# A change to a kernel

A Trainium2 kernel in raw Bass for eight cores. Each change is traced through the code before it is run; then its result is given, and at the end why.

## The inputs

From the reference program:

~~~python
kernel_name = 'mk_prb_d1_jaxref_1024_7db675'
def setup_inputs(seed: int = 0):
    np.random.seed(seed)
    _w = jnp.asarray
    def _L0_attn_setup():
        import jax, jax.numpy as jnp
        import numpy as np
        D_MODEL = 1024
        N_HEADS = 16
        D_LATENT = 256
        HEAD_DIM = D_MODEL // N_HEADS
        def apply_rope(x):
            B, T, H, D = x.shape
            inv_freq = 1.0 / 10000.0 ** (jnp.arange(0, D, 2, dtype=jnp.float32) / D)
            t = jnp.arange(T, dtype=jnp.float32)
            freqs = t[:, None] * inv_freq[None, :]
            sin_f = jnp.sin(freqs)[None, :, None, :]
            cos_f = jnp.cos(freqs)[None, :, None, :]
            x1, x2 = jnp.split(x, 2, axis=-1)
            return jnp.concatenate([x1 * cos_f - x2 * sin_f, x1 * sin_f + x2 * cos_f], axis=-1)
        key = jax.random.key(seed)
        ks = jax.random.split(key, 10)
        B, T = (4, 4096)
        s = lambda fan_in: 1.0 / np.sqrt(fan_in)
        return {'x': jax.random.normal(ks[0], (B, T, D_MODEL), dtype=jnp.float32), 'Wq': jax.random.normal(ks[1], (D_MODEL, D_MODEL), dtype=jnp.float32) * s(D_MODEL), 'bq': jnp.zeros((D_MODEL,), jnp.float32), 'Wdown': jax.random.normal(ks[2], (D_MODEL, D_LATENT), dtype=jnp.float32) * s(D_MODEL), 'bdown': jnp.zeros((D_LATENT,), jnp.float32), 'Wup': jax.random.normal(ks[3], (D_LATENT, 2 * D_MODEL), dtype=jnp.float32) * s(D_LATENT), 'bup': jnp.zeros((2 * D_MODEL,), jnp.float32), 'Wout': jax.random.normal(ks[4], (D_MODEL, D_MODEL), dtype=jnp.float32) * s(D_MODEL), 'bout': jnp.zeros((D_MODEL,), jnp.float32)}
    _L0_attn_in = _L0_attn_setup()
    def _L0_ffn_setup():
        import jax, jax.numpy as jnp
        import numpy as np
        B, S, H, E = (2, 8192, 1024, 8)
        SCALE = 0.5
        key = jax.random.key(seed)
        k1, k2 = jax.random.split(key)
        x = jax.random.normal(k1, (B, S, H), dtype=jnp.float32)
        gate_w = jax.random.normal(k2, (E, H), dtype=jnp.float32) * 0.02
        coeff = SCALE * (1.0 + 0.05 * jnp.arange(E, dtype=jnp.float32))
        expert_w = coeff[:, None, None] * jnp.eye(H, dtype=jnp.float32)
        return {'x': x, 'gate_w': gate_w, 'expert_w': expert_w}
    _L0_ffn_in = _L0_ffn_setup()
    _d = {
        "L0_attn_x": _L0_attn_in["x"],
        "L0_attn_Wq": _L0_attn_in["Wq"],
        "L0_attn_bq": _L0_attn_in["bq"],
        "L0_attn_Wdown": _L0_attn_in["Wdown"],
        "L0_attn_bdown": _L0_attn_in["bdown"],
        "L0_attn_Wup": _L0_attn_in["Wup"],
        "L0_attn_bup": _L0_attn_in["bup"],
        "L0_attn_Wout": _L0_attn_in["Wout"],
        "L0_attn_bout": _L0_attn_in["bout"],
        "L0_ffn_gate_w": _L0_ffn_in["gate_w"],
        "L0_ffn_expert_w": _L0_ffn_in["expert_w"],
    }
    _x0 = _d["L0_attn_x"]
    _d["L0_attn_x"] = jax.random.normal(jax.random.fold_in(jax.random.key(seed), 1), (16, 4096, 1024), dtype=_x0.dtype)
    del _x0
    return _d
~~~

## The kernel

This version passes the check below. Parts that the changes do not touch are left out, as marked.

~~~python
import numpy as np
from contextlib import ExitStack
import concourse.bass as bass
import concourse.mybir as mybir
F32 = mybir.dt.float32
BF16 = mybir.dt.bfloat16
I32 = mybir.dt.int32
U32 = mybir.dt.uint32
AF = mybir.ActivationFunctionType
ALU = mybir.AluOpType
AX = mybir.AxisListType
D = 1024
TT = 256
BIG = float(2**30)
EPS = 1e-5
NOROW = 1000000.0
# ... lines 17 to 24 stand in the diff
        for name in ORDER:
            tile = k - 2 if name[0] == "W" else k
            if name[0] == "P":
# ... lines 28 to 32 left out
def build_core(NT):
    ntok = NT*TT
    NS = NT*2
    NB = NS + 7
    NQ = NT*4
    nc = bass.Bass("TRN2", target_bir_lowering=False)
    dram = lambda name, shape, dt, kind: nc.dram_tensor(name, shape, dt, kind=kind).ap()
# ... lines 40 to 49 left out
    ew_d = dram("ew", [8, D, D], F32, "ExternalInput")
    out_d = dram("out", [ntok, D], F32, "ExternalOutput")
    WeB_d = dram("WeB", [8, D, D], BF16, "Internal")
    WeT_d = dram("WeT", [8, 8, 128, D], BF16, "Internal")
# ... lines 54 to 57 left out
    E = ctx.enter_context
    sb = lambda name, shape, dt: E(nc.sbuf_tensor(name, shape, dt))
# ... lines 60 to 62 left out
    XN = [sb(f"XN{h}", [128, D], F32) for h in range(2)]
    HI = [sb(f"HI{h}", [128, D], BF16) for h in range(2)]
    LO = [sb(f"LO{h}", [128, D], BF16) for h in range(2)]
    iotaE = sb("iotaE", [128, 8], F32)
    iotaK = sb("iotaK", [128, NS], F32)
    iotaR = sb("iotaR", [128, 128], F32)
    iotaB = sb("iotaB", [128, NB], F32)
    tokv = sb("tokv", [128, NS], F32)
    itmp = sb("itmp", [128, 128], I32)
    Ltri = sb("Ltri", [128, 128], BF16)
    ones = sb("ones", [128, 128], BF16)
    m8 = sb("m8", [128, NS], F32)
    e8 = sb("e8", [128, NS], F32)
# ... lines 76 to 78 left out
    pos = sb("pos", [128, NS], F32)
    posi = sb("posi", [128, NS], I32)
    pbi = sb("pbi", [128, NS], I32)
    pbf = sb("pbf", [128, NS], F32)
    prf = sb("prf", [128, NS], F32)
    ebw = sb("ebw", [1, 8*NB], F32)
    ebf = sb("ebf", [1, NB], F32)
    ebi = sb("ebi", [1, NB], I32)
    tbl = sb("tbl", [128, NB], F32)
    tbn = sb("tbn", [128, NB], F32)
# ... lines 89 to 108 stand in the diff
    bqc = s1("bqc", [128, 8], F32)
    bkr = s1("bkr", [128, 8], F32)
    bk8 = s1("bk8", [128, 8], F32)
    bdc = s1("bdc", [128, 2], F32)
    BNS = s1("BNS", [128, 24], F32)
    MV = s1("MV", [128, 4], F32)
    RS = s1("RS", [128, 2], F32)
    LV = s1("LV", [128, 2], F32)
    warm = s1("warm", [128, 1], F32)
    NM = s1("NM", [128, 32], F32)
# ... lines 119 to 125 stand in the diff
    GW = Kx[1][0:8, 0:2048].bitcast(F32)
    GWh, GWl = Qx[1][0:8, 0:D], Qx[1][0:8, D:2*D]
    p1.close()
    WeS = [sb(f"WeS{kc}", [128, 8, D], BF16) for kc in range(8)]
    GTr = [sb(f"GTr{r}", [128, D], BF16) for r in range(3)]
    Gr = [HI[0], HI[1], LO[0], LO[1]] + [sb(f"Gr{r}", [128, D], BF16) for r in range(2)]
    Rr = [sb(f"Rr{r}", [128, D], F32) for r in range(NG)]
    ps = lambda name, shape, dt: E(nc.psum_tensor(name, shape, dt))
    SB = [ps(f"SB{r}", [128, 512], F32) for r in range(2)]
    AVB = ps("AVB", [128, 512], F32)
    DB = [ps(f"DB{r}", [128, 512], F32) for r in range(3)]
    PTB = ps("PTB", [128, 1024], BF16)
    TB = ps("TB", [128, 1024], BF16)
    U = unit_numbers(NT)
    sem = lambda name: E(nc.semaphore(name))
    s_c = sem("const_step"); s_id = sem("identity_done"); s_mk = sem("masks_done"); s_const = sem("const_done"); s_mkst = sem("mask_stored")
    s_wq = [sem(f"wq_loaded{j}") for j in range(4)]; s_wdn = sem("wdown_loaded"); s_wuk = sem("wupk_loaded"); s_wuv = sem("wupv_loaded")
    s_wo = sem("wout_loaded"); s_bias = sem("bias_loaded"); s_gf = sem("gate_loaded"); s_brow = sem("bout_rows_loaded"); s_bv = sem("v_bias_rows_loaded")
    s_bk8 = sem("bk8_done"); s_gt = sem("gate_split"); s_gtt = sem("gate_transposed"); s_gte = sem("gate_T_evacuated"); s_x = [sem(f"x_loaded{r}") for r in range(XR)]
    s_bn = sem("bn_done"); s_mv = sem("mean_var_done"); s_lv = sem("ln_var_done"); s_rs = sem("rstd_done"); s_xn = sem("xn_done"); s_xa = sem("x_plus_xn"); s_xs = sem("xsum_done")
    s_hi = sem("hi_done"); s_lo = sem("lo_done")
    s_his = [sem(f"hi_stored{h}") for h in range(2)]
    s_tt = sem("x_transposed"); s_tev = sem("xT_evacuated")
    s_dense = sem("dense_done"); s_df = [sem(f"dense_evacuated{b}") for b in range(3)]
    s_qmv = sem("q_odd_moved"); s_kmv = sem("k_odd_moved"); s_qmk = sem("q_mask_back"); s_kmk = sem("k_mask_back")
    s_vst = [sem(f"v_stored{h}") for h in range(2)]; s_v8 = [sem(f"v8_loaded{h}") for h in range(2)]
    s_smm = sem("scores_done"); s_max = sem("max_done"); s_sub = sem("max_subtracted"); s_exp = sem("exp_done")
    s_sum = sem("p_summed"); s_rd = sem("recip_done"); s_v0 = sem("v_zeros_done")
    s_scl = sem("p_scaled"); s_pt = sem("p_transposed"); s_ptev = sem("pT_evacuated")
    s_av = sem("av_done"); s_avev = sem("av_evacuated")
# ... lines 156 to 162 stand in the diff
    s_sc = [sem(f"rows_scattered{r}") for r in range(NG)]
    s_bt = sem("block_transposed"); s_btev = sem("block_T_evacuated"); s_bm = sem("block_mm"); s_badd = sem("block_added")
    block = E(nc.Block())
    def q_cols(b, grp):
# ... lines 167 to 177 stand in the diff
        g.memset(epsc[:, :], EPS)
        g.memset(Ltri[:, :], 1.0)
        g.iota(itmp[:, 0:128], pattern=[[1, 128]], base=0, channel_multiplier=0).then_inc(s_c, 1)
# ... lines 181 to 185 left out
        g.memset(ones[:, :], 1.0).then_inc(s_c, 1)
# ... lines 187 to 195 left out
        for kc in range(2):
            g.dma_start(WupK[:, kc*D:(kc+1)*D].rearrange("p (h d) -> p h d", d=64),
                        Wup_d.rearrange("(k p) (h u d) -> k p u h d", p=128, u=2, d=64)[kc, :, 0]).then_inc(s_wuk, 16)
        load_wq(2)
        load_wq(3)
        def lo(i, h):
            g.wait_ge(s_hi, 2*i + h + 1)
            if i:
                g.wait_ge(s_tt, 4*(i-1) + h + 3)
            g.tensor_tensor(LO[h][:, :], XN[h][:, :], HI[h][:, :], ALU.subtract).then_inc(s_lo, 1)
        def scale(n):
            g.wait_ge(s_rd, n + 1)
            p3 = Pb[n % 3][:, :].rearrange("p (g x) -> p g x", g=8)
            r3 = R4[:, (n % 4)*8:(n % 4)*8+8].unsqueeze(2).broadcast_to([128, 8, 64])
            g.tensor_tensor(p3, p3, r3, ALU.mult).then_inc(s_scl, 1)
        def x_sum(i, h):
            k = 2*i + h
            xs = X[i % XR][:, h*D:(h+1)*D]
            g.wait_ge(s_xn, k + 1)
            g.tensor_tensor(xs, xs, XN[h][:, :], ALU.add).then_inc(s_xa, 1)
            if k == 0:
# ... lines 217 to 222 stand in the diff
            for par in range(2):
                g.dma_start(WupV[:, kc*D+par*512:kc*D+par*512+512].rearrange("p (c d) -> p c d", d=64),
                            wup[kc, :, 1, par]).then_inc(s_wuv, 16)
# ... lines 226 to 230 left out
        g.dma_start(WoutS[:, :].rearrange("p (k f) -> p k f", k=8),
                    Wout_d.rearrange("(k p) f -> p k f", p=128)).then_inc(s_wo, 16)
        for h in range(2):
            x_sum(0, h)
        g.affine_select(out=Ltri[:, :], in_=Ltri[:, :], compare_op=ALU.is_gt, fill=0.0,
                        base=0, pattern=[[1, 128]], channel_multiplier=-1)
        g.tensor_copy(iotaR[:, :], itmp[:, 0:128])
        g.tensor_copy(iotaB[:, :], itmp[:, 0:NB])
        g.tensor_scalar(iotaK[:, :], itmp[:, 0:NS], 128.0, None, ALU.mult)
        g.tensor_scalar(iotaE[:, :], itmp[:, 0:8], -8.0, None, ALU.add).then_inc(s_c, 1)
        g.wait_ge(s_c, 3)
# ... lines 242 to 262 stand in the diff
                g.wait_ge(s_bt, j - NG + 1)
            g.indirect_dma_start(out=Gr[j % NG][:, :], out_offset=None, in_=xh_d,
                                 in_offset=bass.IndirectOffsetOnAxis(ap=idx[:, j:j+1], axis=0),
                                 bounds_check=bound, oob_is_err=False).then_inc(s_g[j % NG], 16)
        def gather_rows(j):
            if j >= NG:
                g.wait_ge(s_sc[j % NG], 16*(j//NG))
# ... lines 270 to 281 stand in the diff
            if i >= NT - XR:
                g.wait_ge(s_o1[i % XR], 32*(i//XR + 1))
        for j in range(NG - 2):
            gather_rows(j)
        for j in range(NB):
            if j + NG - 1 < NB:
                gather_hi(j + NG - 1)
            if j + NG - 2 < NB:
# ... lines 290 to 294 left out
        for r in range(NG):
            g.wait_ge(s_sc[r], 16*((NB - 1 - r)//NG + 1))
    @block.sync
    def sp(sy):
        def load_x(i):
            if i >= XR:
                sy.wait_ge(s_o1[i % XR], 32*(i//XR))
            sy.dma_start(X[i % XR][:, :].rearrange("p (h f) -> p h f", f=D),
                         x_d[i*TT:(i+1)*TT, :].rearrange("(h p) f -> p h f", p=128)).then_inc(s_x[i % XR], 16)
        def store_rows(i, h):
            u = U["W" + str(2*h + 1), i]
            sy.wait_ge(s_df[u % 3], u//3 + 1)
            u = U["W" + str(2*h), i]
            sy.wait_ge(s_df[u % 3], u//3 + 1)
            sy.dma_start(out_d[i*TT+h*128:i*TT+(h+1)*128, :],
                         X[i % XR][:, h*D:(h+1)*D]).then_inc(s_o1[i % XR], 16)
        def store_hi(i, h):
            sy.wait_ge(s_hi, 2*i + h + 1)
            sy.dma_start(xh_d[i*TT+h*128:i*TT+(h+1)*128, :], HI[h][:, :]).then_inc(s_his[h], 16)
        def transpose_we(m):
            e, c, r = m//8, m % 8, m % 4
            if m % 8 == 0:
                sy.wait_ge(s_web[e], 16)
            if m >= 4:
                sy.wait_ge(s_wst[r], 16*(m//4))
            sy.dma_start(WXS[r][:, :], WeB_d[e][:, c*128:(c+1)*128], transpose=True).then_inc(s_wx[r], 16)
        def store_we(m):
# ... lines 322 to 327 stand in the diff
        load_x(1)
        bv = bup_d.rearrange("(c o u d) -> u o c d", o=2, u=2, d=64)
        for par in range(2):
            sy.dma_start(bvB[:, par*512:par*512+512].rearrange("p (c d) -> p c d", d=64),
# ... lines 332 to 338 left out
        for r in range(2):
            sy.dma_start(Qx[r][64:68, 2048:4096], mk_d[0]).then_inc(s_mkst, 16)
            sy.dma_start(Kx[r][64:68, 2048:4096], mk_d[1]).then_inc(s_mkst, 16)
        done_x = 0
        for k in range(NT + 2):
# ... lines 344 to 350 stand in the diff
                    transpose_we(m)
# ... lines 352 to 362 stand in the diff
                for m in range(4*(k-3), 4*(k-3)+4):
                    transpose_we(m)
                    done_x = m + 1
            if k + 2 < NT:
                load_x(k + 2)
            if i < NT:
                b = i % 2
                for j in range(4):
                    u = U["Q" + str(j), i]
                    sy.wait_ge(s_df[u % 3], u//3 + 1)
# ... lines 373 to 378 stand in the diff
                    u = U["K" + str(j), i]
                    sy.wait_ge(s_df[u % 3], u//3 + 1)
                sy.dma_start(Kx[b][0:64, 2048:4096], Kx[b][64:128, 0:2048]).then_inc(s_kmv, 16)
                for h in range(2):
                    for j in range(2):
                        u = U["V" + str(2*h + j), i]
# ... lines 385 to 387 left out
                    sy.dma_start(v_d[b, h*128:(h+1)*128, :], VST[h][:, :]).then_inc(s_vst[h], 16)
                    if h == 0:
                        sy.wait_ge(s_kmv, 16*(i+1))
                        sy.dma_start(Kx[b][64:68, 0:2048], mk_d[1]).then_inc(s_kmk, 16)
                        if k + 1 < NT:
                            store_hi(k + 1, 1)
                    sy.wait_ge(s_vst[h], 16*(i+1))
                    if i >= 2:
                        sy.wait_ge(s_av, 4*(i-1))
                    for o in range(2):
# ... lines 398 to 411 stand in the diff
            if u >= 3:
                t.wait_ge(s_df[u % 3], u//3)
            return DB[u % 3]
        def transposes(i, j):
            h, low = TORD[j]//2, TORD[j] % 2
            if low:
# ... lines 418 to 422 left out
            src = LO[h] if low else HI[h]
            for c in range(8):
                last = t.transpose(TB[:, c*128:(c+1)*128], src[:, c*128:(c+1)*128], identb[:, :])
            last.then_inc(s_tt, 1)
        def q_unit(i, j):
            db = bank(U["Q" + str(j), i])
            if i == 0:
                t.wait_ge(s_wq[j], 16)
            for c in (2*j, 2*j + 1):
                for kc in range(8):
                    last = t.matmul(db[:, (c % 2)*TT:(c % 2)*TT+TT], WqS[:, kc*D+c*128:kc*D+(c+1)*128],
                                    xnT[i % 2][:, kc*TT:(kc+1)*TT], start=(kc == 0), stop=(kc == 7))
            last.then_inc(s_dense, 1)
        def lat_unit(i):
            db = bank(U["lat", i])
# ... lines 438 to 440 left out
            for c in range(2):
                for kc in range(8):
                    last = t.matmul(db[:, c*TT:(c+1)*TT], WdownS[:, kc*256+c*128:kc*256+(c+1)*128],
                                    xnT[i % 2][:, kc*TT:(kc+1)*TT], start=(kc == 0), stop=(kc == 7))
            last.then_inc(s_dense, 1)
        def gate_unit(i):
            db = bank(U["gate", i])
# ... lines 448 to 450 left out
            for h in range(2):
                for src, low in ((xnT[i % 2], 0), (loT, 1)):
                    for kc in range(8):
                        last = t.matmul(db[:, h*16:(h+1)*16], src[:, kc*TT+h*128:kc*TT+(h+1)*128],
                                        GT[:, kc*16:(kc+1)*16], start=(low == 0 and kc == 0), stop=(low == 1 and kc == 7))
            last.then_inc(s_dense, 1)
        def k_unit(i, j):
            db = bank(U["K" + str(j), i])
# ... lines 459 to 462 left out
            for c in (2*j, 2*j + 1):
                for kc in range(2):
                    last = t.matmul(db[:, (c % 2)*TT:(c % 2)*TT+TT], WupK[:, kc*D+c*128:kc*D+(c+1)*128],
                                    latT[:, kc*TT:(kc+1)*TT], start=(kc == 0), stop=(kc == 1))
            last.then_inc(s_dense, 1)
        def v_unit(i, j):
            db = bank(U["V" + str(j), i])
# ... lines 470 to 472 left out
            for kc in range(2):
                last = t.matmul(db[:, :], latT[:, kc*TT+h*128:kc*TT+(h+1)*128],
                                WupV[:, kc*D+par*512:kc*D+par*512+512], start=(kc == 0), stop=(kc == 1))
            last.then_inc(s_dense, 1)
        def w_unit(i, j):
            db = bank(U["W" + str(j), i])
# ... lines 479 to 482 left out
            for c in range(8):
                last = t.matmul(db[:, :], OST[i % 2][:, c*TT+h*128:c*TT+(h+1)*128],
                                WoutS[:, c*D+half*512:c*D+half*512+512], start=(c == 0), stop=(c == 7))
            last.then_inc(s_dense, 1)
        def scores(n):
# ... lines 488 to 495 left out
            for blk in range(4):
                for o in range(2):
                    for a2 in range(2):
                        grp = q*16 + blk*4 + a2*2 + o
                        last = t.matmul(SB[n % 2][a2*64:a2*64+64, blk*128+o*64:blk*128+o*64+64],
                                        q_cols(i % 2, grp), k_cols(i % 2, grp), start=True, stop=True)
            last.then_inc(s_smm, 1)
        def p_transposes(n):
            t.wait_ge(s_scl, n + 1)
# ... lines 505 to 508 left out
            for gg in range(4):
                last = t.transpose(PTB[:, gg*128:(gg+1)*128], Pb[n % 3][:, gg*128:(gg+1)*128], identb[:, :])
            last.then_inc(s_pt, 1)
        def av(n):
# ... lines 513 to 520 left out
            for blk in range(4):
                for a2 in range(2):
                    grp = q*8 + blk*2 + a2
                    for o in range(2):
                        v8 = V8[i % 2][o][:, grp*64:grp*64+64]
                        cols = blk*128 + a2*64 + o*32
                        for par in range(2):
                            last = t.matmul(AVB[par*64:par*64+64, cols:cols+32], v8,
# ... lines 529 to 539 stand in the diff
        t.wait_ge(s_gt, 2)
        for kc in range(8):
            for low, src in ((0, GWh), (1, GWl)):
                last = t.transpose(PTB[:, kc*16+low*8:kc*16+low*8+8], src[:, kc*128:(kc+1)*128], identb[0:8, 0:8])
        last.then_inc(s_gtt, 1)
        for k in range(NT + 2):
            p, w, nxt = k < NT, 0 <= k - 2 < NT, k + 1 < NT
            for s in range(8):
                n = 4*(k-1) + s//2
                if s % 2 == 0 and 0 <= n < NQ:
                    scores(n)
                if p and s == 0:
                    lat_unit(k)
                if p and s == 1:
                    q_unit(k, 1)
# ... lines 555 to 560 stand in the diff
                    v_unit(k, 1)
                if w and s == 4:
                    w_unit(k - 2, 0)
# ... lines 564 to 571 left out
                if s % 2 == 0 and 0 <= n - 1 < NQ:
                    p_transposes(n - 1)
                if s % 2 == 1 and 0 <= n - 1 < NQ:
# ... lines 575 to 583 left out
                    k_unit(k, 3)
                    v_unit(k, 0)
                if p and s == 5:
# ... lines 587 to 601 stand in the diff
            t.wait_ge(s_g[j % NG], 16*(j//NG + 1))
            if j >= 2:
                t.wait_ge(s_btev, j - 1)
            for c in range(8):
                last = t.transpose(TBS[j % 2][:, c*128:(c+1)*128], Gr[j % NG][:, c*128:(c+1)*128], identb[:, :])
            last.then_inc(s_bt, 1)
        t.wait_ge(s_idx, 1)
        t.wait_ge(s_ebi, 1)
        for u in (len(U) - 1, len(U) - 2, len(U) - 3):
# ... lines 611 to 618 left out
        for j in range(NB):
            reg = r_next
            e = t.snap(reg, donate=True, min_val=0, max_val=7)
            if j + 1 < NB:
# ... lines 623 to 625 left out
            if j < 8:
                t.wait_ge(s_we[j], 128)
# ... lines 628 to 631 left out
            for half in range(2):
                for kc in range(8):
                    w = WeS[kc][:, bass.ds(e, 1), half*512:half*512+512]
                    last = t.matmul(SETS[j % 3][half][:, :], GTr[j % 3][:, kc*128:(kc+1)*128], w,
                                    start=(kc == 0), stop=(kc == 7))
                    held.add(last.concise().split("R[")[1].split("]")[0])
                last.then_inc(s_bm, 1)
# ... lines 639 to 643 left out
    def act(a):
# ... lines 645 to 649 left out
        def rstd(i, h):
# ... lines 651 to 655 left out
            a.activation(RS[:, h:h+1], LV[:, h:h+1], AF.Exp, scale=-0.5).then_inc(s_rs, 1)
        def hi(i, h):
            a.wait_ge(s_xn, 2*i + h + 1)
            if i:
                a.wait_ge(s_tt, 4*(i-1) + h + 1)
                a.wait_ge(s_his[h], 16*i)
                a.wait_ge(s_lo, 2*(i-1) + h + 1)
            a.copy(HI[h][:, :], XN[h][:, :]).then_inc(s_hi, 1)
        def t_evac(i, j):
            h, low = TORD[j]//2, TORD[j] % 2
            a.wait_ge(s_tt, 4*i + j + 1)
            dst = loT if low else xnT[i % 2]
            a.copy(dst[:, :].rearrange("p (c x) -> p c x", x=TT)[:, :, h*128:(h+1)*128],
                   TB[:, :].rearrange("p (c x) -> p c x", x=128)).then_inc(s_tev, 1)
        def lat_evac(i):
            u = U["lat", i]
            a.wait_ge(s_dense, u + 1)
            if i == 0:
                a.wait_ge(s_bias, 64)
            for c in range(2):
                last = a.activation(latT[:, c*TT:(c+1)*TT], DB[u % 3][:, c*TT:(c+1)*TT], AF.Identity,
                                    bias=bdc[:, c:c+1])
            last.then_inc(s_df[u % 3], 1)
        def gate_evac(i):
            u = U["gate", i]
            a.wait_ge(s_dense, u + 1)
            a.copy(SC[:, 32*i:32*i+32], DB[u % 3][:, 0:32]).then_inc(s_df[u % 3], 1)
        def k_evac(i, j):
            u = U["K" + str(j), i]
            a.wait_ge(s_dense, u + 1)
            if i >= 2 and j == 0:
                a.wait_ge(s_smm, 4*(i-1))
# ... lines 688 to 690 left out
            for c in (2*j, 2*j + 1):
                last = a.activation(Kx[i % 2][:, c*TT:(c+1)*TT].rearrange("p (t g) -> p t g", t=4),
                                    DB[u % 3][:, (c % 2)*TT:(c % 2)*TT+TT].rearrange("p (g t) -> p t g", t=4),
                                    AF.Identity, bias=bk8[:, c:c+1], scale=0.125)
            last.then_inc(s_df[u % 3], 1)
        def av_evac(n):
            i, q = n//4, n % 4
            a.wait_ge(s_av, n + 1)
            if q == 0 and i >= 2:
                a.wait_ge(s_dense, U["W3", i-2] + 1)
# ... lines 701 to 708 left out
        def pt_evac(n):
            a.wait_ge(s_pt, n + 1)
            if n >= 2:
                a.wait_ge(s_av, n - 1)
# ... lines 713 to 723 left out
        for k in range(NT + 2):
            p = k < NT
            for s in range(8):
# ... lines 727 to 731 left out
                if s % 2 == 0 and 0 <= n < NQ:
# ... lines 733 to 735 left out
                if s % 2 == 0 and 0 <= n - 1 < NQ:
                    pt_evac(n - 1)
                if s % 2 == 1 and 0 <= n - 1 < NQ:
# ... lines 739 to 747 left out
                if k + 1 < NT and s in (2, 4):
                    hi(k + 1, s//2 - 1)
                if k + 1 < NT and s >= 4:
# ... lines 751 to 757 stand in the diff
                a.wait_ge(s_bm, 2*(j-2))
            a.copy(GTr[j % 3][:, :], TBS[j % 2][:, :]).then_inc(s_btev, 1)
    @block.vector
    def dve(v):
        def ln_stats(i, h):
            k = 2*i + h
            if h == 0:
                v.wait_ge(s_x[i % XR], 16*(i//XR + 1))
            xs = X[i % XR][:, h*D:(h+1)*D]
# ... lines 767 to 770 left out
        def ln_norm(i, h):
            k = 2*i + h
            xs = X[i % XR][:, h*D:(h+1)*D]
            v.wait_ge(s_rs, k + 1)
            if i:
                v.wait_ge(s_xa, 2*(i-1) + h + 1)
                v.wait_ge(s_hi, 2*(i-1) + h + 1)
                v.wait_ge(s_lo, 2*(i-1) + h + 1)
            v.tensor_scalar(XN[h][:, :], xs, MV[:, 2*h:2*h+1], RS[:, h:h+1],
                            ALU.subtract, ALU.mult).then_inc(s_xn, 1)
        def q_evac(i, j):
            u = U["Q" + str(j), i]
            v.wait_ge(s_dense, u + 1)
            if i >= 2 and j == 0:
                v.wait_ge(s_smm, 4*(i-1))
# ... lines 786 to 788 left out
            v.tensor_tensor(dst, src, bias, ALU.add).then_inc(s_df[u % 3], 1)
        def w_evac(i, j):
            u = U["W" + str(j), i]
            h, half = j//2, j % 2
            v.wait_ge(s_dense, u + 1)
            xs = X[i % XR][:, h*D+half*512:h*D+half*512+512]
            if j == 0:
                v.wait_ge(s_xs, 2*i + 2)
            v.tensor_tensor(xs, DB[u % 3][:, :], xs, ALU.add).then_inc(s_df[u % 3], 1)
        def row_max(n):
            v.wait_ge(s_smm, n + 1)
# ... lines 800 to 803 left out
            v.tensor_tensor(s3, s3, nm.unsqueeze(2).broadcast_to([128, 8, 64]), ALU.add).then_inc(s_sub, 1)
        def p_sum(n):
            v.wait_ge(s_exp, n + 1)
            if n >= 4:
                v.wait_ge(s_scl, n - 3)
            su = SU[:, (n % 4)*8:(n % 4)*8+8]
            v.tensor_reduce(su, Pb[n % 3][:, :].rearrange("p (g x) -> p g x", g=8), AX.X, ALU.add).then_inc(s_sum, 1)
            v.wait_ge(s_sum, n + 1)
            v.reciprocal(R4[:, (n % 4)*8:(n % 4)*8+8], su).then_inc(s_rd, 1)
        def v_evac(i, j):
            u = U["V" + str(j), i]
            h, par = j//2, j % 2
            v.wait_ge(s_dense, u + 1)
            if i and par == 0:
                v.wait_ge(s_vst[h], 16*i)
            if i == 0 and j == 0:
                v.wait_ge(s_bv, 32)
            v.tensor_tensor(VST[h][:, par*512:par*512+512], DB[u % 3][:, :], bvB[:, par*512:par*512+512],
                            ALU.add).then_inc(s_df[u % 3], 1)
        fA, fB = XN[0][:, 0:8*NS], XN[0][:, 512:512+8*NS]
        fC, fD = XN[1][:, 0:8*NS], XN[1][:, 512:512+8*NS]
        OH = HI[0][:, 0:8*NS]
        step = [0]
        def done(inst):
            inst.then_inc(s_so, 1)
            step[0] += 1
            v.wait_ge(s_so, step[0])
        def choose():
            u = U["gate", NT - 1]
            v.wait_ge(s_df[u % 3], u//3 + 1)
            v.wait_ge(s_hi, 2*NT)
            v.wait_ge(s_lo, 2*NT)
            v.wait_ge(s_tt, 4*NT)
            for h in range(2):
                v.wait_ge(s_his[h], 16*NT)
            se = lambda f: f.rearrange("p (s e) -> p s e", e=8)
            sc3 = SC[:, :].rearrange("p (s x) -> p s x", x=16)
            iE = iotaE[:, :].unsqueeze(1).broadcast_to([128, NS, 8])
            done(v.tensor_tensor(se(fA), sc3[:, :, 0:8], sc3[:, :, 8:16], ALU.add))
            done(v.tensor_reduce(m8[:, :], se(fA), AX.X, ALU.max))
            done(v.tensor_tensor(se(fB), se(fA), m8[:, :].unsqueeze(2).broadcast_to([128, NS, 8]), ALU.is_equal))
            done(v.tensor_tensor(se(fB), se(fB), iE, ALU.mult))
# ... lines 846 to 870 stand in the diff
            done(v.tensor_reduce(nb[:, :], es(b), AX.X, ALU.add))
            done(v.tensor_scalar(nb[:, :], nb[:, :], 1.0, None, ALU.max))
            done(v.tensor_copy(pfx[0][:, :], nb[:, :]))
            for r, k in enumerate((1, 2, 4)):
                src, dst = pfx[r % 2], pfx[(r + 1) % 2]
                v.tensor_copy(dst[:, 0:k], src[:, 0:k])
# ... lines 877 to 882 stand in the diff
            done(v.tensor_tensor(se(fB), se(fB), se(OH), ALU.mult))
            done(v.tensor_reduce(pos[:, :], se(fB), AX.X, ALU.add))
            done(v.tensor_copy(posi[:, :], pos[:, :]))
            done(v.tensor_scalar(pbi[:, :], posi[:, :], 7, None, ALU.logical_shift_right))
            done(v.tensor_copy(pbf[:, :], pbi[:, :]))
            done(v.scalar_tensor_tensor(prf[:, :], pbf[:, :], -128.0, pos[:, :], ALU.mult, ALU.add))
            eb3 = ebw[:, :].rearrange("p (j e) -> p j e", e=8)
            done(v.tensor_tensor(eb3, iotaB[0:1, :].unsqueeze(2).broadcast_to([1, NB, 8]),
# ... lines 891 to 909 stand in the diff
                v.memset(Gr[r][:, :], 0.0)
            v.memset(Gr[3][:, :], 0.0).then_inc(s_z, 1)
        for r in range(2):
            v.memset(V8[r][0][64:128, :], 0.0)
            last = v.memset(V8[r][1][0:64, :], 0.0)
        last.then_inc(s_v0, 1)
# ... lines 916 to 924 left out
        v.tensor_scalar(bk8[:, :], bkr[:, :], 0.125, None, ALU.mult).then_inc(s_bk8, 1)
        for k in range(NT + 2):
            p, w = k < NT, 0 <= k - 2 < NT
            for s in range(8):
                n = 4*(k-1) + s//2
                if s % 2 == 0 and 0 <= n < NQ:
                    row_max(n)
                if p and s < 4:
                    q_evac(k, s)
                if p and s in (4, 6):
                    v_evac(k, s - 3)
                if k + 1 < NT and s in (2, 4):
                    ln_norm(k + 1, s//2 - 1)
                if w and s in (5, 7):
                    w_evac(k - 2, s - 5)
                if s % 2 == 0 and 0 <= n < NQ:
                    p_sum(n)
                if p and s in (3, 5):
                    v_evac(k, s - 3)
                if k + 1 < NT and s in (1, 3):
# ... lines 945 to 959 stand in the diff
        for j in range(NB):
            v.wait_ge(s_r[j % NG], 16*(j//NG + 1))
            for half in range(2):
                v.wait_ge(s_bm, 2*j + half + 1)
                rs = Rr[j % NG][:, half*512:half*512+512]
                v.tensor_tensor(rs, SETS[j % 3][half][:, :], rs, ALU.add).then_inc(s_badd, 1)
# ... lines 966 to 998 left out
~~~

## The check

Each version is built for the chip and then run in the instruction-level simulator with its race detector on. The run must end, and the outputs must be finite and agree with the reference within bounds. A version can fail by a data race, a semaphore race, a deadlock, NaN or inf, wrong values, a read of memory that it has not written, or a refusal by the build. The simulator fills memory that was never written with NaN and refuses most reads of bytes that still belong to an earlier tile.

## Change 1, to the kernel above

~~~diff
--- before.py
+++ after.py
@@ -17,8 +17,8 @@
 XR = 5
 NG = 6
 TORD = (0, 2, 1, 3)
-ORDER = ("lat", "gate", "Q0", "Q1", "K0", "K1", "Q2", "K2", "Q3", "K3", "V0", "V1", "W0", "W1", "V2", "V3",
-         "W2", "W3", "PSP", "PST")
+ORDER = ("lat", "gate", "Q0", "Q1", "K0", "K1", "Q2", "K2", "PSP", "PST", "Q3", "K3", "V0", "V1", "W0", "W1",
+         "V2", "V3", "W2", "W3")
 def unit_numbers(NT):
     number = {}
     for k in range(NT + 2):
@@ -89,20 +89,27 @@
     idx = sb("idx", [128, NB], U32)
     p1 = ExitStack()
     s1 = lambda name, shape, dt: p1.enter_context(nc.sbuf_tensor(name, shape, dt))
+    xnT, Qx, Kx, V8 = [None]*2, [None]*2, [None]*2, [None]*2
+    LA, LB = (NT - 2) % 2, (NT - 1) % 2
+    WXS = [p1.enter_context(nc.sbuf_tensor(f"WXS{r}", [128, D], BF16, is_transpose_dest=True)) for r in range(4)]
+    loT = s1("loT", [128, 8*TT], BF16)
+    xnT[LA] = s1(f"xnT{LA}", [128, 8*TT], BF16)
     WqS = s1("WqS", [128, 8*D], BF16)
+    xnT[LB] = s1(f"xnT{LB}", [128, 8*TT], BF16)
     WdownS = s1("WdownS", [128, 8*256], BF16)
     WupK = s1("WupK", [128, 2*D], BF16)
     WupV = s1("WupV", [128, 2*D], BF16)
-    xnT = [s1(f"xnT{r}", [128, 8*TT], BF16) for r in range(2)]
-    loT = s1("loT", [128, 8*TT], BF16)
-    WXS = [p1.enter_context(nc.sbuf_tensor(f"WXS{r}", [128, D], BF16, is_transpose_dest=True)) for r in range(4)]
+    Qx[LA] = s1(f"Qx{LA}", [128, 4096], BF16)
+    Kx[LA] = s1(f"Kx{LA}", [128, 4096], BF16)
+    V8[LA] = [s1(f"V8{b}{LA}", [128, 32*64], BF16) for b in range(2)]
+    VST = [s1(f"VST{h}", [128, D], BF16) for h in range(2)]
+    bvB = s1("bvB", [128, D], F32)
+    Qx[LB] = s1(f"Qx{LB}", [128, 4096], BF16)
+    Kx[LB] = s1(f"Kx{LB}", [128, 4096], BF16)
+    WoutS = s1("WoutS", [128, 8*D], BF16)
+    V8[LB] = [s1(f"V8{b}{LB}", [128, 32*64], BF16) for b in range(2)]
+    OST = [s1(f"OST{r}", [128, 8*TT], BF16) for r in range(2)]
     latT = s1("latT", [128, 2*TT], BF16)
-    VST = [s1(f"VST{h}", [128, D], BF16) for h in range(2)]
-    Qx = [s1(f"Qx{r}", [128, 4096], BF16) for r in range(2)]
-    Kx = [s1(f"Kx{r}", [128, 4096], BF16) for r in range(2)]
-    V8 = [[s1(f"V8{b}{r}", [128, 32*64], BF16) for b in range(2)] for r in range(2)]
-    WoutS = s1("WoutS", [128, 8*D], BF16)
-    OST = [s1(f"OST{r}", [128, 8*TT], BF16) for r in range(2)]
     Pb = [s1(f"P{r}", [128, 512], BF16) for r in range(3)]
     PT = [s1(f"PT{r}", [128, 512], BF16) for r in range(2)]
     GT = s1("GT", [128, 128], BF16)
@@ -119,7 +126,6 @@
     SU = s1("SU", [128, 32], F32)
     R4 = s1("R4", [128, 32], F32)
     mkQ, mkK = OST[0][0:4, :], OST[1][0:4, :]
-    bvB = s1("bvB", [128, D], F32)
     boB = s1("boB", [128, D], F32)
     XO = {r: s1(f"X{r}", [128, 2*D], F32) for r in (2, 3, 4, 0, 1)}
     X = [XO[r] for r in range(XR)]
@@ -156,7 +162,7 @@
     s_o1 = [sem(f"rows_stored{r}") for r in range(XR)]
     s_web = [sem(f"we_cast{e}") for e in range(8)]; s_wx = [sem(f"we_transposed{r}") for r in range(4)]
     s_wst = [sem(f"we_stored{r}") for r in range(4)]
-    s_so = sem("sort_step"); s_oh = sem("onehot_done"); s_hot = sem("slot_onehots"); s_tbm = sem("table_mm")
+    s_so = sem("sort_step"); s_oh = sem("onehot_done"); s_hot = sem("numbers_of_slots"); s_rk = sem("rank_onehots"); s_he = sem("block_onehots"); s_tbm = sem("table_mm")
     s_idx = sem("table_done"); s_ebi = sem("block_experts_done"); s_z = sem("gather_rows_zeroed")
     s_we = [sem(f"we_loaded{e}") for e in range(8)]
     s_g = [sem(f"hi_gathered{r}") for r in range(NG)]; s_r = [sem(f"rows_gathered{r}") for r in range(NG)]
@@ -167,11 +173,12 @@
         return Qx[b][0:68, :].rearrange("p (x g) -> p g x", g=64)[:, grp]
     def k_cols(b, grp):
         return Kx[b][0:68, :].rearrange("p (o c t g) -> p g t o c", o=2, c=8, t=4)[:, grp]
-    HR = [HI[1][:, r*256:(r+1)*256].bitcast(F32) for r in range(4)]
-    HB = [(LO[0] if r < 2 else LO[1])[:, (r % 2)*2*NB:(r % 2 + 1)*2*NB].bitcast(F32) for r in range(4)]
-    def hot_slices(slot):
-        per = NS//8
-        return (max(0, slot - 1)*per, slot*per) if 1 <= slot <= 8 else (0, 0)
+    HR = [HI[1], LO[0]]
+    HB = [XN[r][:, :].bitcast(BF16)[:, 0:16*NB] for r in range(2)]
+    HE = [XN[r][:, :].bitcast(BF16)[:, 16*NB:24*NB] for r in range(2)]
+    NBAT = NS//8
+    def hot_batches(k, slot):
+        return range((slot - 1)*NBAT//4, slot*NBAT//4) if k == NT and 1 <= slot <= 4 else ()
     @block.gpsimd
     def pool(g):
         g.memset(identb[:, :], 0.0)
@@ -217,6 +224,8 @@
                 g.wait_ge(s_brow, 16)
             g.wait_ge(s_xa, k + 1)
             g.tensor_tensor(xs, xs, boB[:, :], ALU.add).then_inc(s_xs, 1)
+        def cast_we(e):
+            g.dma_start(WeB_d[e], ew_d[e]).then_inc(s_web[e], 16)
         lo(0, 0)
         lo(0, 1)
         for kc in range(2):
@@ -242,21 +251,6 @@
         g.iota(itmp[:, 0:NS], pattern=[[128, NS]], base=1, channel_multiplier=1).then_inc(s_c, 1)
         g.wait_ge(s_c, 4)
         g.tensor_copy(tokv[:, :], itmp[:, 0:NS]).then_inc(s_const, 1)
-        for k in range(NT + 2):
-            if 1 <= k <= 16 and k % 2 == 1 and k//2 < 8:
-                g.dma_start(WeB_d[k//2], ew_d[k//2]).then_inc(s_web[k//2], 16)
-            for s in range(8):
-                n = 4*(k-1) + s//2
-                if s % 2 == 0 and 0 <= n < NQ:
-                    scale(n)
-                if s == 0 and 1 <= k < NT:
-                    x_sum(k, 1)
-                if s == 6 and k + 1 < NT:
-                    x_sum(k + 1, 0)
-                if k + 1 < NT and s in (3, 5):
-                    lo(k + 1, (s - 3)//2)
-        for e in range((NT + 2)//2 if NT < 16 else 8, 8):
-            g.dma_start(WeB_d[e], ew_d[e]).then_inc(s_web[e], 16)
         bound = g.to_reg(ntok - 1)
         def gather_hi(j):
             if j >= NG:
@@ -270,12 +264,40 @@
             g.indirect_dma_start(out=Rr[j % NG][:, :], out_offset=None, in_=out_d,
                                  in_offset=bass.IndirectOffsetOnAxis(ap=idx[:, j:j+1], axis=0),
                                  bounds_check=bound, oob_is_err=False).then_inc(s_r[j % NG], 16)
-        g.wait_ge(s_idx, 1)
-        for h in range(2):
-            g.wait_ge(s_his[h], 16*NT)
-        g.wait_ge(s_z, 1)
-        for j in range(4):
-            gather_hi(j)
+        def first_gathers():
+            g.wait_ge(s_idx, 1)
+            for h in range(2):
+                g.wait_ge(s_his[h], 16*NT)
+            g.wait_ge(s_z, 1)
+            for j in range(4):
+                gather_hi(j)
+        def numbers(b):
+            g.wait_ge(s_he, b + 1)
+            he = HE[b % 2].rearrange("p (s j) -> p s j", s=8)
+            hb = HB[b % 2].rearrange("p (u s j) -> p u s j", u=2, s=8)
+            g.tensor_tensor(hb[:, 0], he, tokv[:, 0:1].unsqueeze(2).broadcast_to([128, 8, NB]), ALU.mult)
+            g.tensor_tensor(hb[:, 1], he, iotaR[:, b*8:b*8+8].unsqueeze(2).broadcast_to([128, 8, NB]),
+                            ALU.mult).then_inc(s_hot, 1)
+        for k in range(NT + 2):
+            if k % 2 == 1 and k <= min(15, NT - 3):
+                cast_we(k//2)
+            if k == NT - 2:
+                for e in range((min(15, NT - 3) + 1)//2, 8):
+                    cast_we(e)
+            for s in range(8):
+                n = 4*(k-1) + s//2
+                if s % 2 == 0 and 0 <= n < NQ:
+                    scale(n)
+                if s == 0 and 1 <= k < NT:
+                    x_sum(k, 1)
+                if s == 6 and k + 1 < NT:
+                    x_sum(k + 1, 0)
+                if k + 1 < NT and s in (3, 5):
+                    lo(k + 1, (s - 3)//2)
+                for b in hot_batches(k, s):
+                    numbers(b)
+                if k == NT and s == 7:
+                    first_gathers()
         g.wait_ge(s_z, 2)
         gather_hi(4)
         for i in range(NT):
@@ -322,6 +344,10 @@
             e, c, r = m//8, m % 8, m % 4
             sy.wait_ge(s_wx[r], 16*(m//4 + 1))
             sy.dma_start(WeT_d[e, c], WXS[r][:, :]).then_inc(s_wst[r], 16)
+        def load_we(kc, end=0):
+            for e in range(8):
+                for c in range(kc, max(end, kc + 1)):
+                    sy.dma_start(WeS[c][:, e], WeT_d[e, c]).then_inc(s_we[e], 16)
         load_x(0)
         sy.dma_start(GW, gw_d).then_inc(s_gf, 16)
         sy.dma_start(boB[:, :], bout_d.partition_broadcast(128)).then_inc(s_brow, 16)
@@ -344,7 +370,7 @@
             i = k
             if k >= 3:
                 store_rows(k - 3, 1)
-            if k == NT:
+            if k == NT - 1:
                 for m in range(max(0, done_x - 4), done_x):
                     store_we(m)
                 for m in range(done_x, 64):
@@ -352,11 +378,14 @@
                     store_we(m)
                 for r in range(4):
                     sy.wait_ge(s_wst[r], 16*16)
-                sy.wait_ge(s_dense, U["V3", NT-1] + 1)
-                for e in range(8):
-                    for kc in range(3):
-                        sy.dma_start(WeS[kc][:, e], WeT_d[e, kc]).then_inc(s_we[e], 16)
-            if 3 <= k < 19 and k < NT:
+                sy.wait_ge(s_dense, U["gate", NT-1] + 1)
+                load_we(0)
+            if k == NT:
+                sy.wait_ge(s_av, NQ - 4)
+                for h in range(2):
+                    sy.wait_ge(s_vst[h], 16*NT)
+                load_we(4)
+            if 3 <= k < 19 and k < NT - 1:
                 for m in range(4*(k-3), 4*(k-3)+4):
                     if m >= 4:
                         store_we(m - 4)
@@ -373,6 +402,9 @@
                 sy.dma_start(Qx[b][0:64, 2048:4096], Qx[b][64:128, 0:2048]).then_inc(s_qmv, 16)
                 if k + 1 < NT:
                     store_hi(k + 1, 0)
+                else:
+                    sy.wait_ge(s_dense, U["Q3", i] + 1)
+                    load_we(1)
                 sy.wait_ge(s_qmv, 16*(i+1))
                 sy.dma_start(Qx[b][64:68, 0:2048], mk_d[0]).then_inc(s_qmk, 16)
                 for j in range(4):
@@ -398,14 +430,20 @@
                         sy.dma_start(V8[b][o][o*64:o*64+64, h*1024:(h+1)*1024].rearrange("p (g d) -> p g d", d=64),
                                      v_d[b, h*128:(h+1)*128, :].rearrange(
                                          "(g o t) (q d) -> o (t q) g d", o=2, t=4, d=64)[o]).then_inc(s_v8[h], 16)
+            if k == NT - 1:
+                sy.wait_ge(s_dense, U["V3", k] + 1)
+                load_we(2)
+                sy.wait_ge(s_smm, NQ - 4)
+                load_we(3)
             if k >= 2 and k - 2 < NT:
                 store_rows(k - 2, 0)
+            if k == NT:
+                sy.wait_ge(s_smm, NQ)
+                load_we(5)
         store_rows(NT - 1, 1)
         sy.wait_ge(s_dense, len(U))
         sy.wait_ge(s_av, NQ)
-        for e in range(8):
-            for kc in range(3, 8):
-                sy.dma_start(WeS[kc][:, e], WeT_d[e, kc]).then_inc(s_we[e], 16)
+        load_we(6, 8)
     @block.tensor
     def pe(t):
         def bank(u):
@@ -529,11 +567,15 @@
                                             PT[n % 2][:, blk*128+a2*64+par*32:blk*128+a2*64+par*32+32],
                                             start=True, stop=True)
             last.then_inc(s_av, 1)
-        def table_mm(slot):
-            for s in range(*hot_slices(slot)):
-                t.wait_ge(s_hot, s + 1)
-                t.matmul(TB[:, 0:2*NB].bitcast(F32), HR[s % 4], HB[s % 4],
-                         start=(s == 0), stop=(s == NS - 1)).then_inc(s_tbm, 1)
+        def table_mm(b):
+            t.wait_ge(s_hot, b + 1)
+            t.wait_ge(s_rk, b + 1)
+            hb = HB[b % 2].rearrange("p (u s j) -> p s u j", u=2, s=8)
+            for s in range(8):
+                last = t.matmul(TB[:, 0:4*NB].bitcast(F32).rearrange("p (u j) -> p u j", u=2),
+                                HR[b % 2][:, s*128:s*128+128], hb[:, s],
+                                start=(b == 0 and s == 0), stop=(b == NBAT - 1 and s == 7))
+            last.then_inc(s_tbm, 1)
         t.wait_ge(s_id, 1)
         for j in range(4):
             transposes(0, j)
@@ -555,6 +597,13 @@
                 if p and s == 2:
                     k_unit(k, 1)
                     q_unit(k, 2)
+                if k == NT - 1 and s == 3:
+                    t.wait_ge(s_const, 1)
+                    t.wait_ge(s_oh, 1)
+                    db = bank(U["PSP"])
+                    t.matmul(db[:, 0:8*NS], Ltri[:, :], HI[0][:, 0:8*NS], start=True, stop=True).then_inc(s_dense, 1)
+                    db = bank(U["PST"])
+                    t.matmul(db[:, 0:8*NS], ones[:, :], HI[0][:, 0:8*NS], start=True, stop=True).then_inc(s_dense, 1)
                 if p and s == 3:
                     q_unit(k, 3)
                 if p and s == 4:
@@ -587,15 +636,8 @@
                     v_unit(k, 2)
                 if nxt and s >= 4:
                     transposes(k + 1, s - 4)
-                if k >= NT:
-                    table_mm(8*(k - NT) + s - 1)
-                if k == NT - 1 and s == 7:
-                    t.wait_ge(s_const, 1)
-                    t.wait_ge(s_oh, 1)
-                    db = bank(U["PSP"])
-                    t.matmul(db[:, 0:8*NS], Ltri[:, :], HI[0][:, 0:8*NS], start=True, stop=True).then_inc(s_dense, 1)
-                    db = bank(U["PST"])
-                    t.matmul(db[:, 0:8*NS], ones[:, :], HI[0][:, 0:8*NS], start=True, stop=True).then_inc(s_dense, 1)
+                for b in hot_batches(k, s - 1):
+                    table_mm(b)
         SETS = [(DB[0], DB[1]), (DB[2], AVB), (SB[0], SB[1])]
         TBS = [TB, PTB]
         def block_transposes(j):
@@ -751,7 +793,6 @@
                     t_evac(k + 1, s - 4)
         TBS = [TB, PTB]
         a.wait_ge(s_dense, len(U))
-        a.wait_ge(s_o1[2], 32*((NT - 1 - 2)//XR + 1))
         for j in range(NB):
             a.wait_ge(s_bt, j + 1)
             if j >= 3:
@@ -846,25 +887,28 @@
             done(v.tensor_reduce(e8[:, :], se(fB), AX.X, ALU.min))
             v.tensor_tensor(se(OH), e8[:, :].unsqueeze(2).broadcast_to([128, NS, 8]), iE,
                             ALU.is_equal).then_inc(s_oh, 1)
-        def slots():
+        es = lambda f: f.rearrange("p (e s) -> p e s", e=8)
+        se = lambda f: f.rearrange("p (s e) -> p s e", e=8)
+        steps = (1, 2, 4, 8, 16, 32)[:NS.bit_length() - 1]
+        total = (fC, fD)[len(steps) % 2]
+        spare = (fD, fC)[len(steps) % 2]
+        def counts():
             u = U["PSP"]
             v.wait_ge(s_dense, u + 2)
             v.tensor_copy(fA, DB[u % 3][:, 0:8*NS]).then_inc(s_df[u % 3], 1)
             u = U["PST"]
-            es = lambda f: f.rearrange("p (e s) -> p e s", e=8)
-            se = lambda f: f.rearrange("p (s e) -> p s e", e=8)
             sev = lambda f: f.rearrange("p (s e) -> p e s", e=8)
             v.tensor_copy(es(fC), sev(DB[u % 3][:, 0:8*NS]))
             last = v.tensor_copy(es(fB), sev(DB[u % 3][:, 0:8*NS]))
             last.then_inc(s_df[u % 3], 1)
             v.wait_ge(s_df[u % 3], u//3 + 1)
             a, b = fC, fD
-            k = 1
-            while k < NS:
+            for k in steps:
                 v.tensor_copy(es(b)[:, :, 0:k], es(a)[:, :, 0:k])
                 done(v.tensor_tensor(es(b)[:, :, k:NS], es(a)[:, :, k:NS], es(a)[:, :, 0:NS-k], ALU.add))
                 a, b = b, a
-                k *= 2
+        def bases():
+            a, b = total, spare
             tot = es(a)[:, :, NS-1:NS]
             done(v.tensor_tensor(es(b), tot.broadcast_to([128, 8, NS]),
                                  iotaK[:, :].unsqueeze(1).broadcast_to([128, 8, NS]), ALU.is_gt))
@@ -877,6 +921,8 @@
                 done(v.tensor_tensor(dst[:, k:8], src[:, k:8], src[:, 0:8-k], ALU.add))
             done(v.tensor_tensor(pfx[0][:, :], pfx[1][:, :], nb[:, :], ALU.subtract))
             done(v.tensor_scalar(base[:, :], pfx[0][:, :], 128.0, None, ALU.mult))
+        def slots():
+            a = total
             done(v.tensor_tensor(es(a), es(a), es(fB), ALU.subtract))
             done(v.tensor_tensor(se(fB), se(fA), es(a).rearrange("p e s -> p s e"), ALU.add))
             done(v.tensor_tensor(se(fB), se(fB), base[:, :].unsqueeze(1).broadcast_to([128, NS, 8]), ALU.add))
@@ -891,19 +937,21 @@
                                  pfx[0][0:1, :].unsqueeze(1).broadcast_to([1, NB, 8]), ALU.is_ge))
             done(v.tensor_reduce(ebf[:, :], eb3, AX.X, ALU.add))
             v.tensor_scalar(ebi[:, :], ebf[:, :], -1.0, None, ALU.add).then_inc(s_ebi, 1)
-        def slot_onehots(slot):
-            for s in range(*hot_slices(slot)):
-                if s >= 4:
-                    v.wait_ge(s_tbm, s - 3)
-                if s == 0:
-                    v.wait_ge(s_const, 1)
-                v.tensor_scalar(HR[s % 4], iotaR[:, :], prf[:, s:s+1], None, ALU.is_equal)
-                v.tensor_scalar(HB[s % 4], iotaB[:, :], pbf[:, s:s+1], tokv[:, s:s+1],
-                                ALU.is_equal, ALU.mult).then_inc(s_hot, 1)
+        def onehots(b):
+            if b >= 2:
+                v.wait_ge(s_tbm, b - 1)
+            v.tensor_tensor(HE[b % 2].rearrange("p (s j) -> p s j", s=8),
+                            iotaB[:, :].unsqueeze(1).broadcast_to([128, 8, NB]),
+                            pbf[:, b*8:b*8+8].unsqueeze(2).broadcast_to([128, 8, NB]), ALU.is_equal).then_inc(s_he, 1)
+            v.tensor_tensor(HR[b % 2][:, :].rearrange("p (s r) -> p s r", s=8),
+                            iotaR[:, :].unsqueeze(1).broadcast_to([128, 8, 128]),
+                            prf[:, b*8:b*8+8].unsqueeze(2).broadcast_to([128, 8, 128]), ALU.is_equal).then_inc(s_rk, 1)
         def table():
-            v.wait_ge(s_tbm, NS)
-            done(v.tensor_scalar(tbn[:, :], TB[:, 0:2*NB].bitcast(F32), 0.0, NOROW, ALU.is_equal, ALU.mult))
-            done(v.scalar_tensor_tensor(tbl[:, :], TB[:, 0:2*NB].bitcast(F32), -1.0, tbn[:, :], ALU.add, ALU.add))
+            v.wait_ge(s_tbm, NBAT)
+            low, high = TB[:, 0:2*NB].bitcast(F32), TB[:, 2*NB:4*NB].bitcast(F32)
+            done(v.tensor_scalar(tbn[:, :], low, 0.0, NOROW, ALU.is_equal, ALU.mult))
+            done(v.scalar_tensor_tensor(tbl[:, :], low, -1.0, tbn[:, :], ALU.add, ALU.add))
+            done(v.scalar_tensor_tensor(tbl[:, :], high, 128.0, tbl[:, :], ALU.mult, ALU.add))
             done(v.tensor_scalar(tbl[:, :], tbl[:, :], 0.0, None, ALU.max))
             v.tensor_copy(idx[:, :], tbl[:, :]).then_inc(s_idx, 1)
             for r in range(3):
@@ -945,15 +993,20 @@
                     ln_stats(k + 1, s//2)
                 if w and s in (5, 7):
                     w_evac(k - 2, s - 4)
-                if k == NT - 1 and s == 4:
+                if k == NT - 1 and s == 1:
                     choose()
-                if k == NT and s == 0:
+                if k == NT - 1 and s == 3:
+                    counts()
+                if k == NT - 1 and s == 5:
+                    bases()
+                if k == NT - 1 and s == 7:
                     slots()
-                if k >= NT:
-                    slot_onehots(8*(k - NT) + s)
-                if k == NT + 1 and s == 2:
+                for b in hot_batches(k, s):
+                    onehots(b)
+                if k == NT and s == 5:
                     table()
-        v.wait_ge(s_o1[2], 32*((NT - 1 - 2)//XR + 1))
+        v.wait_ge(s_scl, NQ)
+        v.wait_ge(s_xs, 2*NT)
         v.memset(Gr[4][:, :], 0.0)
         v.memset(Gr[5][:, :], 0.0).then_inc(s_z, 1)
         SETS = [(DB[0], DB[1]), (DB[2], AVB), (SB[0], SB[1])]
~~~

### Trace

1. Hunks, in the diff's order.
   - `ORDER`: "PSP","PST" move between "K2" and "Q3". This renumbers units over banks DB[0..2].
   - SBUF order in p1: xnT, Qx, Kx, V8, WXS, loT, bvB and others are reordered; no shape changes.
   - Semaphores: s_rk and s_he are added; s_hot changes meaning.
   - HR, HB and HE become HI[1]/LO[0] and bf16 views of XN; `hot_batches` replaces `hot_slices`.
   - Pool: `cast_we`, `first_gathers` and `numbers` enter the main loop.
   - SP: `load_we` fills the WeS slices in stages.
   - PE: `table_mm` works in batches; the PSP/PST matmuls move from s == 7 to s == 3 of k = NT-1.
   - ACT: the wait on s_o1[2] before the block phase goes.
   - DVE: `slots` splits into counts, bases and slots; choose moves from s == 4 to s == 1, counts goes to s == 3, bases to 5, slots to 7; `onehots` and `table` move to k = NT; the wait before the Gr[4], Gr[5] memsets changes.

2. Sizes. The input has 16*4096 = 65536 rows over eight cores, so 8192 per core if split evenly. With TT = 256 that gives NT = 32, NS = 64, NB = 71, NQ = 128, NBAT = 8. XN viewed as BF16 has 2048 columns. HB takes 16*71 = 1136 and HE ends at 24*71 = 1704, so both fit. HR holds 8*128 = 1024 columns, which is exactly HI[1] or LO[0]. The matmul output is 2*71 = 142 fp32, 568 bytes, inside TB's bank. `hot_batches(NT, 1..4)` gives batches 0-1, 2-3, 4-5 and 6-7. The counts agree with `v.wait_ge(s_tbm, NBAT)`.

3. Numbers in bf16. HB low holds tokv[:,0], at most 128 with base 1, and HB high holds iotaR values up to 63 (b*8+s). Both are exact in bf16. The table rebuilds low - 1 + 128*high, which is the token index. An empty place has low 0, receives NOROW, and has high 0. This closes.

4. Casts. `k <= min(15, 29)` with odd k gives k = 1,3,...,15, experts 0 to 7. At k = 30 the loop is range(8, 8), empty. SP first needs s_web[e] in `transpose_we(8e)`, at k = 3+2e; expert 0 is cast at k = 1 and expert 7 at k = 15. No expert is missed.

5. The reads of XN before choose overwrites it. choose writes `fA` = XN[0][:, 0:512]. Its printed waits are the gate's s_df, s_hi, s_lo, s_tt and s_his; none names s_xa or s_xs. On Pool, `x_sum(NT-1, 0)` reads XN[0] at k = 30, s = 6, after `scale(119)` and after the last `lo`. Can DVE reach choose at k = 31, s = 1 before that read ends?
   At the old s == 4, DVE had passed row_max(122). scores(122) follows p_transposes(120) on PE, and that waits for scale(120), which Pool issues after x_sum(31, 0). That chain covered XN[0]. At s == 1 the latest PE results DVE has seen are scores(120) and Q1. PE has then waited only for scale(119), which precedes x_sum(31, 0). On the printed lines nothing orders the pair. The same holds for counts writing fC (XN[1]) at s == 3 against x_sum(31, 1), which follows scale(120) on Pool. Some ACT and PE waits are left out, so this is recorded as a possible data race.

6. The dense banks at k = 31. PE's s == 3 code now is
   `db = bank(U["PSP"])` ... `db = bank(U["PST"])` ..., then `q_unit(k, 3)`.
   Call PSP's number u0. By the new ORDER, PST is u0+1, Q3 is u0+2, K3 is u0+3, V0 is u0+4. The body of `unit_numbers` is partly left out, but `counts` itself waits `s_dense, u + 2` for PSP and PST together, so they are consecutive, and the ORDER list places Q3, K3 and V0 after them. `bank(u)` waits `s_df[u % 3]` for u//3 once u >= 3. The evacuations needed are:
   - PSP, PST and Q3 need units u0-3, u0-2 and u0-1, which are K1, Q2 and K2.
   - K3 needs PSP evacuated.
   - V0 needs PST evacuated.

7. Can PSP itself start? It waits s_const and s_oh. s_oh comes from choose at DVE s == 1, which needs the gate evacuation and Q1, both earlier on PE. Q2 is evacuated by DVE at s == 2, and K1 and K2 by ACT. These waits close, so PE passes PSP, PST and Q3.

8. Who evacuates PSP? Only `counts`: `v.tensor_copy(fA, DB[u % 3][:, 0:8*NS]).then_inc(s_df[u % 3], 1)`. Where does counts stand in DVE's stream at s == 3? The order within one s is: row_max (even s), q_evac (s < 4), v_evac for s in (4, 6), ln_norm, w_evac, p_sum, then `if p and s in (3, 5): v_evac(k, s - 3)`, then ln_stats, w_evac, choose, and `if k == NT - 1 and s == 3: counts()`. For k = 31, s = 3, p is true, so DVE runs q_evac(31, 3), then v_evac(31, 0), then counts.

9. Does v_evac(31, 0) need anything that needs counts? It starts with `v.wait_ge(s_dense, u + 1)` for V0, which is s_dense >= u0+5. Increments from PSP, PST and Q3 bring it to u0+3. The next must come from K3. `k_unit` opens with `bank(U["K3", 31])`, which waits s_df[u0 % 3] >= (u0+3)//3 = u0//3 + 1. Before PSP's evacuation that semaphore stands at u0//3, because each earlier unit in that bank raised it once. The missing increment is the copy in counts, behind v_evac(31, 0) on the same engine.
   The cycle is: DVE v_evac(V0) waits for PE V0; PE is at K3, before V0, waiting for PSP's evacuation; that evacuation is counts, after v_evac(V0) on DVE. Both engines run their streams in order (the Trainium skill's PSUM page: VectorE's queue is strict FIFO, and matmuls start in program order). Even if PE issued V0 ahead of K3, V0's own bank needs PST's evacuation, also in counts.

10. Could another increment break it? s_df at PSP's bank is raised only by evacuations of units in that bank, and later ones wait for PE. s_dense has no increment off PE. In the earlier version PSP and PST came after W3 at the end of k = 31 and slots ran at k = NT, s == 0, so no V unit of that tile stood between them. The cycle is new and independent of timing.

11. Remaining places, briefly. SP would stall at its own later waits on K3 and V units; these follow from the same stall. HB on Pool has s_he before it, and its reuse is held by s_tbm through DVE's onehots(b-2 rule). The WeS aliasing over p1 is not totalled.

12. Weighing. The deadlock in steps 6 to 9 holds on every schedule and stops PE and DVE in tile 31. The unordered XN access of step 5 happens a little earlier, but rests on partly hidden waits and on timing or the detector. The forecast is that the run hangs, with the data race as second candidate.

Verdict before the run: it deadlocks (chance of passing: 3 in 100).

### Result

The version failed with a data race.

~~~text
RaceCondition: Single-core race (core 0)
WRITE(XN0) without proper synchronization with prior op READ(XN0) which is Pool instruction #350, but this WRITE is only synchronized with Pool instructions through #349.
Prior Instruction I-774 :  PL TensorTensor out=[dt.float32@X1_set:[[2048, 128], [1, 1024]]] in=[dt.float32@X1_set:[[2048, 128], [1, 1024]], dt.float32@XN0_set:[[1024, 128], [1, 1024]]] op=AluOpType.add  update:S[x_plus_xn]++1
Current Instruction I-28230 : DVE TensorTensor out=[dt.float32@XN0_set:[[1024, 128], [1, 512]]] in=[dt.float32@SC_set:[[1024, 128], [16, 64], [1, 8]], dt.float32@SC_set+8:[[1024, 128], [16, 64], [1, 8]]] op=AluOpType.add  update:S[sort_step]++1
~~~

## Trying a fix

Step 5 found this: `WRITE(XN0)` I-28230 is the first addition in `choose`, and `READ(XN0)` I-774, Pool #350, is `x_sum(NT-1, 0)`, one past #349. The repair tried here awaits `s_xa`, also for `counts` on XN[1], and removes the deadlock of steps 6 to 9.

~~~diff
--- before.py
+++ after.py
@@ -875,4 +875,5 @@
             v.wait_ge(s_hi, 2*NT)
             v.wait_ge(s_lo, 2*NT)
+            v.wait_ge(s_xa, 2*NT)
             v.wait_ge(s_tt, 4*NT)
             for h in range(2):
@@ -988,4 +989,6 @@
                 if s % 2 == 0 and 0 <= n < NQ:
                     p_sum(n)
+                if k == NT - 1 and s == 3:
+                    counts()
                 if p and s in (3, 5):
                     v_evac(k, s - 3)
@@ -996,6 +999,4 @@
                 if k == NT - 1 and s == 1:
                     choose()
-                if k == NT - 1 and s == 3:
-                    counts()
                 if k == NT - 1 and s == 5:
                     bases()
~~~

`s_xa` at 2*NT covers both last XN reads, and Pool reaches it with only `p_sum(120)`, which DVE runs before `choose`. `counts` now empties PSP and PST before DVE waits for V0, so K3 and V0 get their banks. The new risk is small: Q3 now needs K2 evacuated, in partly hidden ACT order. Early `load_we` copies over reused SBUF could hide another race; printed sizes put each slice behind its readers. Chance of passing: 77 in 100.

The patched version passed the check.

The run confirms the patched version, though not on a chip, and tests no hunk alone. The patch cures the race. For `choose` alone 2*NT - 1 would do, so its overlap with `x_sum(31, 1)` goes; `counts` needs 2*NT. "only `p_sum(120)`" is false: Pool also needs `ln_norm(31, 1)`, earlier on DVE. "Q3 now needs K2 evacuated" comes from change 1's `ORDER`, not from the patch.

## Why change 1 failed

A buffer may be rewritten once the writer has waited for its last reader, directly or through a chain. Before the change, `row_max(122)` supplied that chain through scores(122), p_transposes(120) and scale(120); at s == 1 only scale(119) is covered. By the Trainium skill's architecture page, engines run in parallel and unsynchronised access is a real hazard: on a chip, a late Pool may add scores in place of xn (not run).

The trace in hindsight. Step 5 found the exact pair and the exact missing order; step 12 ranked it wrongly. It called the access dependent "on partly hidden waits and on timing or the detector", although it had noted that the race comes earlier. The detector judges ordering, not timing. `choose` at s == 1 executes before `v_evac(31, 0)` at s == 3, so the race is met first.

A printed count would have made step 5 firmer: `v.wait_ge(s_xa, 2*(i-1) + h + 1)` reaches only 62 at i = 31, while `x_sum(31, 0)` raises s_xa to 63. Step 5 did not count s_xa. The count alone does not decide: the version before the change has the same 62 at `choose` and passed, because the scale(120) chain covered the add. With no direct wait, every printed order passes through scale(120). `row_max(122)` is not its only carrier: `q_evac(31, 3)` at s == 3 has it too, since `q_unit(31, 3)` follows p_transposes(120) on PE. The move to s == 1 puts `choose` before both.

Its second pair, `counts` writing fC against `x_sum(31, 1)`, also has no order on the printed lines of the failing version: PSP follows scale(120), and that add follows scale(120) on Pool. The same wait covers it (not run alone).

The cycle of steps 6 to 9 holds on the printed code, but the check stopped before it. The patched version ran to its end. It puts `counts` ahead of `v_evac(31, 0)`, which cuts this cycle; the moved call stands after `choose` in DVE's stream, so it cannot order the reported pair.

To carry over. When a step that reuses a buffer is moved earlier in an engine's stream, recount which semaphore value each old reader of that buffer reaches and which value the new place has waited for, directly or through a chain of other engines' waits; rank an unordered access that executes first ahead of a later deadlock.
